# A change to a kernel

A Trainium2 kernel in raw Bass. Each change is traced through the code before it is run; then its result is given, and at the end why.

## The inputs

The reference program's inputs, by name, type and shape:

~~~text
L0_attn_a_x: float32 [4, 512, 512]
L0_attn_a_Wq: float32 [512, 512]
L0_attn_a_Wk: float32 [512, 128]
L0_attn_a_Wv: float32 [512, 128]
L0_attn_a_Wo: float32 [512, 512]
L0_attn_b_Wq: float32 [512, 512]
L0_attn_b_bq: float32 [512]
L0_attn_b_Wk: float32 [512, 512]
L0_attn_b_bk: float32 [512]
L0_attn_b_Wv: float32 [512, 512]
L0_attn_b_bv: float32 [512]
L0_attn_b_Wo: float32 [512, 512]
L0_attn_b_bo: float32 [512]
L0_ffn_gate_q: int32 [1376, 512]
L0_ffn_gate_scale: float32 [1376]
L0_ffn_gate_A: float32 [512, 32]
L0_ffn_gate_B: float32 [32, 1376]
L0_ffn_up_q: int32 [1376, 512]
L0_ffn_up_scale: float32 [1376]
L0_ffn_up_A: float32 [512, 32]
L0_ffn_up_B: float32 [32, 1376]
L0_ffn_down_q: int32 [512, 1376]
L0_ffn_down_scale: float32 [512]
L0_ffn_down_A: float32 [1376, 32]
L0_ffn_down_B: float32 [32, 512]
~~~

## The kernel

This version passes the check below. Parts that the changes do not touch are left out, as marked.

~~~python
from contextlib import ExitStack
import numpy as np
import concourse.bass as bass
from concourse import mybir
F32 = mybir.dt.float32
F32R = mybir.dt.float32r
BF16 = mybir.dt.bfloat16
F16 = mybir.dt.float16
I32 = mybir.dt.int32
ALU = mybir.AluOpType
ACT = mybir.ActivationFunctionType
AX_X = mybir.AxisListType.X
P = 128
BATCH, T, D = 4, 512, 512
NT = T // P
KD = D // P
HEADS, HD = 32, 16
KV_GQA = 8
ROPE_BASE = 500000.0
INTER, RANK = 1376, 32
NI = -(-INTER // P)
LAST = INTER - (NI - 1) * P
Q_ZERO, Q_STEP, LR_SCALE = 7.5, 0.005, 0.02
# ... lines 24 to 34 left out
    def __init__(self, sem, per_batch, credit=0):
        self.sem, self.per_batch, self.credit = sem, per_batch, credit
    def at(self, b, k):
        return b * self.per_batch + (k + self.credit)
class Phase:
    def __init__(self, nc):
        self.nc, self.held, self.stack = nc, [], ExitStack()
    def semaphore(self, name):
        self.held.append(self.stack.enter_context(self.nc.semaphore(name)))
# ... lines 44 to 46 left out
    def __exit__(self, *failed):
        if failed[0] is None:
            with self.nc.Block() as block:
                @block.sync
                def _(sp):
                    for s in self.held:
                        sp.sem_clear(s)
        self.stack.close()
class Ring:
    def __init__(self, ctx, phase, nc, name, uses, slots, columns):
# ... lines 57 to 60 left out
        self.filled = [Signal(phase.semaphore(f"{name}_psum{s}_filled"), count[s])
                       for s in range(self.slots)]
        self.freed = [Signal(phase.semaphore(f"{name}_psum{s}_freed"), count[s], 1)
# ... lines 64 to 82 left out
def constants(ctx, nc):
# ... lines 84 to 87 left out
    made = ctx.enter_context(nc.semaphore("constants_cleared"))
# ... lines 89 to 104 left out
class Norm:
    def __init__(self, ctx, phase, nc, name, identf, x_dram):
        sb = lambda n, s, d: ctx.enter_context(nc.sbuf_tensor(f"{name}_{n}", s, d))
        sem = lambda n: phase.semaphore(f"{name}_{n}")
        self.ring = Ring(ctx, phase, nc, f"{name}_norm", [f"X{t}" for t in range(NT)], 2, D)
        self.identf, self.x_dram = identf, x_dram
        self.x = sb("x", [P, NT, D], F32)
        self.xn = sb("xn", [P, 2, D], F32)
        self.xt = sb("xt", [P, 2, KD, T], F32R)
# ... lines 114 to 126 left out
    def load(self, sp, b, t, first=False):
        if not first:
            sp.wait_ge(self.normed.sem, self.normed.at(b, t + 1 - NT))
        sp.dma_start(self.x[:, t, :], self.x_dram[b, t]).then_inc(self.loaded[t].sem, 16)
    def setup(self, dve):
        dve.memset(self.power[:], -0.5)
    def statistics(self, dve, b, t):
# ... lines 134 to 139 left out
        dve.tensor_scalar(self.var[:, t:t + 1], self.mv[:, t, 1:2], EPS, None, ALU.add)\
# ... lines 141 to 145 left out
    def normalise(self, dve, b, t):
# ... lines 147 to 149 left out
        dve.tensor_scalar(self.xn[:, t % 2, :], self.x[:, t, :], self.mv[:, t, 0:1],
                          self.rstd[:, t:t + 1], ALU.subtract, ALU.mult).then_inc(self.normed.sem, 1)
    def transpose(self, pe, b, t):
        out = self.ring.take(pe, b, f"X{t}")
        pe.wait_ge(self.normed.sem, self.normed.at(b, t + 1))
        for f in range(KD):
            mm = pe.transpose(out[:, f * P:(f + 1) * P], self.xn[:, t % 2, f * P:(f + 1) * P],
                              self.identf[:])
        mm.then_inc(self.ring.is_filled(f"X{t}"), 1)
    def split_hi(self, act, b, t):
        src = self.ring.read(act, b, f"X{t}").rearrange("p (f t) -> p f t", f=KD)
        act.copy(self.xt[:, 0, :, t * P:(t + 1) * P], src).then_inc(self.hi_made.sem, 1)
    def split_lo(self, dve, b, t):
        src = self.ring.read(dve, b, f"X{t}").rearrange("p (f t) -> p f t", f=KD)
        dve.wait_ge(self.hi_made.sem, self.hi_made.at(b, t + 1))
        tok = slice(t * P, (t + 1) * P)
        dve.tensor_tensor(self.xt[:, 1, :, tok], src, self.xt[:, 0, :, tok].bitcast(F32), ALU.subtract)\
           .then_inc(self.ring.is_free(f"X{t}"), 1)
def passes(pe, out, pairs, start=True, stop=True):
    for i, (w, x) in enumerate(pairs):
        mm = pe.matmul(out, w, x, start=start and i == 0, stop=stop and i == len(pairs) - 1)
    return mm
class Timetable:
    SUB = 5
    def __init__(self, units, plan, head, n_parts):
        self.units, self.n_parts = units, n_parts
        self.cut = self.SUB * (PAIRS // units)
# ... lines 177 to 185 left out
        for pos, (b, s, i) in enumerate(body):
# ... lines 187 to 190 left out
        for q, x in enumerate(("C0", "C1", "C2", "C3", "O0", "O1", "O2", "O3")):
# ... lines 192 to 205 left out
class Banks:
    def __init__(self, phase, name, psum, n, table):
        self.psum, self.n, self.filled, self.freed, self.places, self.base = psum, n, [], [], {}, {}
        self.filled = [phase.semaphore(f"{name}_task_bank{i}_filled") for i in range(n)]
        self.freed = [phase.semaphore(f"{name}_task_bank{i}_freed") for i in range(n)]
        before = [0] * n
        for key, region, times in (("head", table.head, 1), ("body", table.body, BATCH - 1),
# ... lines 213 to 215 left out
            self.base[key] = (list(before), per)
            self.places[key] = {u: (i % n, i // n) for i, u in enumerate(names)}
# ... lines 218 to 244 left out
def attention(nc, phase, name, consts, x_dram, y_dram, w_dram, kv_heads, units, plan, head,
              rope_dram=None, bias_dram=None, biassel_dram=None):
    identf, identb, mask_qk, mask_kq = consts
# ... lines 248 to 250 left out
    NQ, NKV = HU * HD, KU * HD
    NU = NQ + 2 * NKV
    OO = units * NU
    WN = OO + D
# ... lines 255 to 258 left out
    EW = 512
    NPF = 5
    table = Timetable(units, plan, head, TPARTS)
    HI, LO = 0, 1
    SLOT_HI, SLOT_MID, Q_LO, K_LO = 2, 3, 5, 1
    with ExitStack() as ctx:
        sb = lambda n, s, d: ctx.enter_context(nc.sbuf_tensor(f"{name}_{n}", s, d))
        sem = lambda n: phase.semaphore(f"{name}_{n}")
# ... lines 267 to 269 left out
        banks = Banks(phase, name, ctx.enter_context(nc.psum_tensor(f"{name}_tasks", [P, 2, 512], F32)),
                      2, table)
        x = sb("x", [P, NT, D], F32)
        res = sb("res", [P, 2, D], F32)
        xt = sb("xt", [P, 2, KD, T], F32R)
        ct = sb("ct", [P, 2, KD, T], F32R)
        cx = sb("ctx", [P, NT, D], F32)
        w = sb("w", [P, 2, KD, WN], F32R)
# ... lines 278 to 299 left out
        if biased:
            biasraw, biashi = region[:, 2 * WN:2 * WN + D], region[:, 2 * WN + D:2 * WN + 2 * D]
            selraw = region[:, 2 * WN + 2 * D:2 * WN + 2 * D + (units + 1) * P + 1]
            bias = sb("bias", [P, D], F32R)
# ... lines 304 to 349 left out
        def stack_out(copy, eng, where, u, t, p):
            n = min(8, NST - 8 * p)
            src = banks.read(eng, where, ("T", u, t, p)).bitcast(BF16)[0:STK, 0:n * P]
            copy(stacks[0:STK, u % 2, 8 * p:8 * p + n, t * P:(t + 1) * P],
                 src.rearrange("p (h t) -> p h t", t=P)).then_inc(banks.is_free(where, ("T", u, t, p)), 1)
        if rope:
            MAXIMA_AT = ((1, ()), (1, ()), (2, (0, 1)), (2, (2, 3)), (2, (4, 5)))
        else:
            MAXIMA_AT = ((1, (4, 5)), (1, ()), (2, ()), (2, (0, 1)), (2, (2, 3)))
        FIRST = sum(len(ks) for ahead, ks in MAXIMA_AT if ahead == 2)
        TRANSPOSE_AT, ROWS_AT, VALUES_AT, FINISH_AT = 2, 3, 4, 0
        def following(region, b, s, ahead):
            if s + ahead < PAIRS:
                return b, s + ahead
            return (b + 1, s + ahead - PAIRS) if region is table.body else None
# ... lines 365 to 369 left out
        def whole(eng, part):
            part(table.head, ("head", 0), 0)
            with eng.Fori(0, BATCH - 1) as b:
                part(table.body, ("body", b), b)
            part(table.tail, ("tail", 0), BATCH - 1)
        @block.sync
        def _(sp):
            for i in range(2):
                sp.sem_inc(stored[i].sem, 16)
            for t in range(NT):
                sp.dma_start(x[:, t, :], x_dram[0, t]).then_inc(x_loaded[t].sem, 16)
            for f in range(KD):
                if f >= 2:
                    sp.wait_ge(w_lo_made, f - 1)
                sp.dma_start(wraw[:, f % 2, :], w_dram[:, f, :]).then_inc(w_loaded[f % 2], 16)
            if rope:
                sp.dma_start(trig[:].rearrange("p t a d -> p (t a d)"), rope_dram).then_inc(extra_loaded, 16)
            if biased:
                sp.wait_ge(bias_cleared, 1)
                sp.dma_start(biasraw[0:2 * (units + 1), :], bias_dram).then_inc(extra_loaded, 16)
                sp.dma_start(selraw, biassel_dram).then_inc(extra_loaded, 16)
            def next_tokens(b):
                for t in range(NT):
                    sp.wait_ge(xhi_made.sem, xhi_made.at(b, t + 1))
                    sp.dma_start(x[:, t, :], x_dram[b + 1, t]).then_inc(x_loaded[t].sem, 16)
            def residual(where, b):
                def load(t):
                    sp.wait_ge(stored[t % 2].sem, stored[t % 2].at(b, 16 * (t // 2)))
                    sp.dma_start(res[:, t % 2, :], x_dram[b, t]).then_inc(res_loaded[t % 2].sem, 16)
                load(0)
                load(1)
                for t in range(NT):
                    banks.emptied(sp, where, ("O", 0, t, 0))
                    sp.dma_start(y_dram[b, t], res[:, t % 2, :]).then_inc(stored[t % 2].sem, 16)
                    if t + 2 < NT:
                        load(t + 2)
            with sp.Fori(0, BATCH - 1) as b:
                next_tokens(b)
                residual(("body", b), b)
            residual(("tail", 0), BATCH - 1)
            for i in range(2):
                sp.wait_ge(stored[i].sem, stored[i].at(BATCH, 0))
        @block.gpsimd
        def _(pool):
            ones_rows = slice(MAXROW, ROWS)
# ... lines 415 to 420 left out
            def part(region, where, b0):
                for pos, step in enumerate(region[0]):
# ... lines 423 to 426 left out
                    for _, bb, u, t in table.started(region, pos, 3 if rope else 2, "P"):
# ... lines 428 to 430 left out
                        pool.tensor_tensor(staged[:, t, 0:HU, Q_LO, :], split_cols(r[:, 0:NQ]),
                                           staged[:, t, 0:HU, SLOT_MID, :], ALU.subtract)
                        pool.tensor_tensor(staged[:, t, HU:NST, K_LO, :], split_cols(r[:, NQ:NQ + NKV]),
                                           staged[:, t, HU:NST, SLOT_MID, :], ALU.subtract)
                        pool.tensor_tensor(v[:, u % 2, t, :, 2 * HD:3 * HD], split_cols(r[:, NQ + NKV:NU]),
                                           v[:, u % 2, t, :, HD:2 * HD], ALU.subtract)\
                            .then_inc(low_made.sem, 1)
                    if step is not None:
# ... lines 439 to 441 left out
                        cols = slice(i * EW, (i + 1) * EW)
                        sbk, nth = i % 3, SB[i % 3] * s + i // 3
                        pool.wait_ge(scores_freed[sbk].sem, scores_freed[sbk].at(b, nth + 1))
                        pool.tensor_tensor(pl[:, s % 2, cols], pf[:, n % NPF, :], ph[:, s % 2, cols],
                                           ALU.subtract).then_inc(plo_made.sem, 1)
            whole(pool, part)
        @block.scalar
        def _(act):
# ... lines 450 to 457 left out
            for f in range(KD):
                act.wait_ge(w_loaded[f % 2], 16 * (f // 2 + 1))
                act.copy(w[:, HI, f, :], wraw[:, f % 2, :]).then_inc(w_hi_made, 1)
            if biased:
                act.wait_ge(extra_loaded, 32)
                act.copy(biashi.bitcast(F32R), biasraw)
                act.copy(sel[:].rearrange("p a n -> p (a n)"), selraw[:, 0:(units + 1) * P])\
                   .then_inc(extra_hi, 1)
                act.wait_ge(extra_made, 1)
            act.wait_ge(w_lo_made, KD)
            def part(region, where, b0):
                for pos, step in enumerate(region[0]):
                    for _, u, t, p in table.turned(region, pos, 1):
                        if p % 2 == 1:
                            stack_out(act.copy, act, where, u, t, p)
                    for kind, bb, _, t in table.started(region, pos, 1, "X", "C"):
                        src = banks.read(act, where, (kind, 0, t, 0)).rearrange("p (f t) -> p f t", f=KD)
                        dst, made = (xt, xhi_made) if kind == "X" else (ct, chi_made)
                        act.copy(dst[:, HI, :, t * P:(t + 1) * P], src).then_inc(made.sem, 1)
                    for _, bb, u, t in table.started(region, pos, 1, "P"):
                        psum = banks.read(act, where, ("P", u, t, 0))
                        if not rope:
                            act.copy(staged[:, t, :, SLOT_HI, :], split_cols(psum[:, 0:NQ + NKV]))\
                               .then_inc(qk_hi.sem, 1)
                        act.copy(v[:, u % 2, t, :, 0:HD], split_cols(psum[:, NQ + NKV:NU]))\
                           .then_inc(v_hi.sem, 1)
                    if rope:
                        for _, bb, u, t in table.started(region, pos, 2, "P"):
                            k = u * NT + t
                            act.wait_ge(roped.sem, roped.at(b0 + bb, k + 1))
                            act.copy(staged[:, t, :, SLOT_HI, :], split_cols(rest[:, k % 2, 0:NQ + NKV]))\
                               .then_inc(qk_hi.sem, 1)
                    for _, bb, u, t in table.started(region, pos, 3 if rope else 2, "P"):
                        k = u * NT + t
                        act.wait_ge(qk_rest.sem, qk_rest.at(b0 + bb, k + 1))
                        act.copy(staged[:, t, :, SLOT_MID, :], split_cols(rest[:, k % 2, 0:NQ + NKV]))
                        banks.emptied(act, where, ("P", u, t, 0))
                        act.copy(v[:, u % 2, t, :, HD:2 * HD], split_cols(rest[:, k % 2, NQ + NKV:NU]))\
                           .then_inc(mid_made.sem, 1)
                    if step is not None:
# ... lines 498 to 501 left out
                        cols = slice(i * EW, (i + 1) * EW)
# ... lines 503 to 507 left out
                        act.activation(ph[:, s % 2, cols], scores[:, sbk, :], ACT.Exp, scale=0.25)\
# ... lines 509 to 511 left out
        def _(dve):
# ... lines 513 to 515 left out
            for f in range(KD):
                dve.wait_ge(w_hi_made, f + 1)
                dve.tensor_tensor(w[:, LO, f, :], wraw[:, f % 2, :], w[:, HI, f, :].bitcast(F32),
                                  ALU.subtract).then_inc(w_lo_made, 1)
            if biased:
                dve.wait_ge(extra_hi, 1)
                dve.scalar_tensor_tensor(out=bias[:], in0=biashi, scalar=selraw[:, (units + 1) * P:],
                                         in1=biasraw, op0=ALU.mult, op1=ALU.add).then_inc(extra_made, 1)
            if rope:
                dve.wait_ge(extra_loaded, 16)
            def statistics(b, t):
# ... lines 527 to 532 left out
                dve.tensor_scalar(var[:, t:t + 1], mv[:, t, 1:2], EPS, None, ALU.add)\
                   .then_inc(var_made.sem, 1)
            def normalise(b, t):
                dve.wait_ge(rstd_made.sem, rstd_made.at(b, t + 1))
                dve.tensor_scalar(x[:, t, :], x[:, t, :], mv[:, t, 0:1], rstd[:, t:t + 1],
                                  ALU.subtract, ALU.mult).then_inc(normed.sem, 1)
            def rotate(where, b, u, t):
# ... lines 540 to 546 left out
                for a in range(2):
                    half = slice(a * HD // 2, (a + 1) * HD // 2)
                    dve.tensor_tensor(ta[:, :, a, :], q[:, :, a, :],
                                      trig[:, t, 0:1, half].broadcast_to(shape), ALU.mult)
                    last = dve.tensor_tensor(tb[:, :, a, :], q[:, :, 1 - a, :],
                                             trig[:, t, 1:2, half].broadcast_to(shape), ALU.mult)
                last.then_inc(rope_products.sem, 1)
                dve.wait_ge(rope_products.sem, rope_products.at(b, k + 1))
                dve.tensor_tensor(rest[:, k % 2, 0:NQ + NKV], turned[:, 0, :], turned[:, 1, :],
                                  ALU.add).then_inc(roped.sem, 1)
            def remainder(where, b, u, t):
                k = u * NT + t
                dst = rest[:, k % 2, 0:NQ + NKV]
                if rope:
                    src = dst
# ... lines 562 to 565 left out
                dve.tensor_tensor(split_cols(dst), split_cols(src), staged[:, t, :, SLOT_HI, :],
                                  ALU.subtract).then_inc(qk_rest.sem, 1)
            def value_remainder(where, b, u, t):
                k = u * NT + t
                src = banks.read(dve, where, ("P", u, t, 0))[:, NQ + NKV:NU]
                dve.tensor_tensor(split_cols(rest[:, k % 2, NQ + NKV:NU]), split_cols(src),
                                  v[:, u % 2, t, :, 0:HD], ALU.subtract)\
# ... lines 573 to 594 left out
            def split_max(b, s):
# ... lines 596 to 599 left out
                dve.tensor_tensor(nr, nm, np_[:, :, :, 0], ALU.subtract).then_inc(nmax_chain.sem, 1)
# ... lines 601 to 603 left out
                dve.tensor_tensor(np_[:, :, :, 2], nr, np_[:, :, :, 1], ALU.subtract)\
# ... lines 605 to 611 left out
            def finish(b, s):
# ... lines 613 to 615 left out
                dve.tensor_reduce(osum[:], a[:, :, 0:3 * HD].rearrange("p g (s d) -> p g d s", s=3),
                                  AX_X, ALU.add)
                dve.reciprocal(rden[:, s % 2, :], a[:, :, 3 * HD]).then_inc(av_read.sem, 1)
                dve.wait_ge(av_read.sem, av_read.at(b, s + 1))
                dst = cx[:, :, 2 * s * HD:(2 * s + 2) * HD].rearrange("p t (h d) -> p t h d", d=HD)
# ... lines 621 to 623 left out
                dve.tensor_tensor(dst, src, rd, ALU.mult).then_inc(ctx_made.sem, 1)
            def part(region, where, b0):
                for pos, step in enumerate(region[0]):
                    if step is not None:
# ... lines 628 to 631 left out
                        ahead, ks = MAXIMA_AT[i]
                        if (after := following(region, b, s, ahead)) is not None:
# ... lines 634 to 646 left out
                    for kind, bb, _, t in table.started(region, pos, 1, "X", "C"):
                        src = banks.read(dve, where, (kind, 0, t, 0)).rearrange("p (f t) -> p f t", f=KD)
                        dst, made = (xt, xhi_made) if kind == "X" else (ct, chi_made)
                        dve.wait_ge(made.sem, made.at(b0 + bb, t + 1))
                        tok = slice(t * P, (t + 1) * P)
                        dve.tensor_tensor(dst[:, LO, :, tok], src, dst[:, HI, :, tok].bitcast(F32),
                                          ALU.subtract).then_inc(banks.is_free(where, (kind, 0, t, 0)), 1)
                    for _, bb, _, t in table.started(region, pos, 1, "O"):
                        y = banks.read(dve, where, ("O", 0, t, 0))
                        dve.wait_ge(res_loaded[t % 2].sem, res_loaded[t % 2].at(b0 + bb, 16 * (t // 2 + 1)))
                        dve.tensor_tensor(res[:, t % 2, :], y, res[:, t % 2, :], ALU.add)\
# ... lines 658 to 685 left out
        def _(pe):
            THREE = ((HI, HI), (LO, HI), (HI, LO))
            pe.wait_ge(ones_set, 2)
            pe.wait_ge(shift_set, 1)
            def project(out, src, t, c0, n, bias_row):
                tok = slice(t * P, (t + 1) * P)
                pairs = [(src[:, a, f, tok], w[:, c, f, c0:c0 + n]) for f in range(KD) for a, c in THREE]
                if biased:
                    pairs.append((sel[:, bias_row, :], bias[:, 0:n]))
                return passes(pe, out, pairs)
# ... lines 696 to 730 left out
            def values(b, s, rows_out):
# ... lines 732 to 735 left out
                for qt in range(NT):
                    for i in range(2):
# ... lines 738 to 744 left out
                        mm = passes(pe, av[:, c:c + 3 * HD + 1], pairs)
                mm.then_inc(av_made.sem, 1)
            def transposes(where, b, kind, t):
# ... lines 748 to 753 left out
                for f in range(KD):
                    mm = pe.transpose(out[:, f * P:(f + 1) * P], src[:, t, f * P:(f + 1) * P], identf[:])
                mm.then_inc(banks.is_filled(where, (kind, 0, t, 0)), 1)
            def part(region, where, b0):
                for pos, step in enumerate(region[0]):
                    if step is not None:
# ... lines 760 to 764 left out
                        ahead, ks = MAXIMA_AT[i]
                        if (after := following(region, b, s, ahead)) is not None:
# ... lines 767 to 773 left out
                    for kind, bb, u, t in table.started(region, pos, 0, "X", "C", "P", "O"):
# ... lines 775 to 777 left out
                        elif kind == "P":
                            out = banks.take(pe, where, ("P", u, t, 0))
                            if u == 0:
                                if region is table.head and t == 0:
                                    pe.wait_ge(w_lo_made, KD)
# ... lines 783 to 785 left out
                            project(out[:, 0:NU], xt, t, u * NU, NU, u)\
                                .then_inc(banks.is_filled(where, ("P", u, t, 0)), 1)
                        else:
                            out = banks.take(pe, where, ("O", 0, t, 0))
                            banks.all_emptied(pe, where, [("C", 0, t, 0)], take=("O", 0, t, 0))
                            project(out, ct, t, OO, D, units)\
# ... lines 792 to 802 left out
                    if step is None:
                        if region is table.head and region[0][pos + 1] is not None:
                            banks.all_emptied(pe, where, [("T", 0, t, p)
                                                          for t in range(NT) for p in range(TPARTS)])
                            for k in range(6):
                                max_scores(0, 0, k)
                            max_transposes(0, 0)
                            for k in range(FIRST):
                                max_scores(0, 1, k)
# ... lines 812 to 818 stand in the diff
    for n in range(NI):
        uses += [f"G{n}", f"U{n}"]
    uses += ["Y0", "DA"] + [f"Y{t}" for t in range(1, NT)]
    HI, LO = 0, 1
    RAWS = 3
    with ExitStack() as ctx:
        sb = lambda n, s, d: ctx.enter_context(nc.sbuf_tensor(f"{name}_{n}", s, d))
        sem = lambda n: phase.semaphore(f"{name}_{n}")
# ... lines 827 to 833 stand in the diff
        res = res.rearrange("p (t d) -> p t d", t=NT)
        scales = sb("scales", [P, 2, NI], F32)
        dscale = sb("dscale", [P, D], F32)
        xa_raw = sb("xa_raw", [P, KD * 2 * RANK], F32)
        xa = sb("xa", [P, 2, KD, 2 * RANK], F32R)
        da_raw = sb("da_raw", [P, NI * RANK], F32)
        da = sb("da", [P, 2, NI, RANK], F32R)
        lr_b = [sb(f"{k}_b", [3 * RANK, c], F32R) for k, c in (("gate", INTER), ("up", INTER), ("down", D))]
        lr_x = [sb(f"{k}_x", [3 * RANK, T], F32R) for k in ("gate", "up", "down")]
        ht = sb("ht", [P, 2, NI, T], F32R)
        work = sb("work", [P, 11 * T], F32)
        gate = work[:, 0:T]
        scaled, sig, upv, hid, ysum = (
            work[:, (2 * i + 1) * T:(2 * i + 3) * T].rearrange("p (a t) -> p a t", a=2) for i in range(5))
        raw_loaded = [sem(f"raw{i}_loaded") for i in range(RAWS)]
        res_loaded = [Signal(sem(f"res{t}_loaded"), 16) for t in range(NT)]
# ... lines 850 to 855 stand in the diff
        b_scaled, b_hi, b_made = sem("b_scaled"), sem("b_hi"), sem("b_made")
        cleared = sem("cleared")
        lrx_hi = Signal(sem("lowrank_hi"), 2)
        p1_scaled = Signal(sem("scaled"), 2 * NI)
        silu_made = Signal(sem("silu_made"), NI)
        hid_made = Signal(sem("hid_made"), NI)
        hid_hi = Signal(sem("hid_hi"), NI)
        hid_lo = Signal(sem("hid_lo"), NI, 2)
        y_part = Signal(sem("y_part"), 2 * NT)
        def rows(n):
# ... lines 866 to 875 stand in the diff
        B_LO = (2, 1, 2)
        STATS_AT, NORMALISE_AT = 1, 6
        block = ctx.enter_context(nc.Block())
        @block.sync
        def _(sp):
# ... lines 881 to 898 stand in the diff
                    for t in range(NT):
                        norm.load(sp, b + 1, t)
                for t in range(NT):
                    sp.wait_ge(stored[t].sem, stored[t].at(b, 0))
                    sp.dma_start(res[:, t, :], x_dram[b, t]).then_inc(res_loaded[t].sem, 16)
                for t in range(NT):
                    ring.emptied(sp, b, f"Y{t}")
                    sp.dma_start(y_dram[b, t], res[:, t, :]).then_inc(stored[t].sem, 16)
            with sp.Fori(0, BATCH - 1) as b:
                batch(b, True)
            batch(BATCH - 1, False)
            for t in range(NT):
                sp.wait_ge(stored[t].sem, stored[t].at(BATCH, 0))
        @block.gpsimd
        def _(pool):
            for t in range(NT):
                norm.root(pool, 0, t)
            def batch(b, ahead):
                for n in range(NI):
                    r = rows(n)
                    pool.wait_ge(hid_hi.sem, hid_hi.at(b, n + 1))
                    pool.tensor_tensor(ht[0:r, LO, n, :], hid[0:r, n % 2, :], ht[0:r, HI, n, :].bitcast(F32),
                                       ALU.subtract).then_inc(hid_lo.sem, 1)
                    if ahead and STATS_AT <= n < STATS_AT + NT:
                        norm.root(pool, b + 1, n - STATS_AT)
            with pool.Fori(0, BATCH - 1) as b:
                batch(b, True)
            batch(BATCH - 1, False)
        @block.scalar
        def _(act):
            ring.give_credits(act)
            norm.ring.give_credits(act)
# ... lines 931 to 943 stand in the diff
                    for r in range(3):
                        if r != X_LO[j]:
                            last = act.copy(lr_x[j][r * RANK:(r + 1) * RANK, :], src)
# ... lines 947 to 952 stand in the diff
                    if n >= 1:
                        ring.emptied(act, b, f"{'GU'[j]}{n - 1}")
                    act.activation(scaled[0:r, j, :], src, ACT.Identity, scale=scales[0:r, j, n:n + 1])\
                       .then_inc(p1_scaled.sem, 1)
                def silu(n):
                    r = rows(n)
                    ring.emptied(act, b, f"G{n}")
                    act.activation(sig[0:r, n % 2, :], gate[0:r, :], ACT.Silu).then_inc(silu_made.sem, 1)
                def hidden_hi(n):
                    r = rows(n)
                    act.wait_ge(hid_made.sem, hid_made.at(b, n + 1))
                    act.copy(ht[0:r, HI, n, :], hid[0:r, n % 2, :]).then_inc(hid_hi.sem, 1)
                for n in range(NI + 1):
                    if n < NI:
                        scale(n, 0)
                        scale(n, 1)
                        silu(n)
                    if n >= 1:
                        hidden_hi(n - 1)
                if ahead:
                    norm.split_hi(act, b + 1, 0)
                    norm.split_hi(act, b + 1, 1)
                lowrank_hi("DA", 2, 0).then_inc(lrx_hi.sem, 1)
                if ahead:
                    norm.split_hi(act, b + 1, 2)
                    norm.split_hi(act, b + 1, 3)
            with act.Fori(0, BATCH - 1) as b:
                batch(b, True)
            batch(BATCH - 1, False)
        @block.vector
        def _(dve):
            norm.setup(dve)
            for t in range(NT + 1):
                if t < NT:
                    norm.statistics(dve, 0, t)
                if t >= 1:
                    norm.normalise(dve, 0, t - 1)
# ... lines 990 to 1017 stand in the diff
                    return dve.tensor_tensor(lr_x[j][X_LO[j] * RANK:(X_LO[j] + 1) * RANK, :], src,
                                             lr_x[j][hi:hi + RANK, :].bitcast(F32), ALU.subtract)
                dve.wait_ge(lrx_hi.sem, lrx_hi.at(b, 1))
                lowrank_lo("A", 0, 0)
                lowrank_lo("A", 1, 1).then_inc(ring.is_free("A"), 1)
                def add_lowrank(n, j):
# ... lines 1024 to 1028 left out
                    dst = gate[0:r, :] if j == 0 else upv[0:r, n % 2, :]
                    dve.tensor_tensor(dst, src, scaled[0:r, j, :], ALU.add)\
                       .then_inc(ring.is_free(f"{'GU'[j]}{n}"), 1)
                def hidden(n):
                    r = rows(n)
                    dve.wait_ge(silu_made.sem, silu_made.at(b, n + 1))
                    ring.emptied(dve, b, f"U{n}")
# ... lines 1036 to 1042 stand in the diff
                    if n >= 1:
                        hidden(n - 1)
                    if ahead and STATS_AT <= n < STATS_AT + NT:
                        norm.statistics(dve, b + 1, n - STATS_AT)
                    if ahead and NORMALISE_AT <= n < NORMALISE_AT + 2:
                        norm.normalise(dve, b + 1, n - NORMALISE_AT)
                if ahead:
                    for t in (0, 1):
                        norm.split_lo(dve, b + 1, t)
                        norm.normalise(dve, b + 1, t + 2)
                dve.wait_ge(lrx_hi.sem, lrx_hi.at(b, 2))
                lowrank_lo("DA", 2, 0).then_inc(ring.is_free("DA"), 1)
                if ahead:
                    norm.split_lo(dve, b + 1, 2)
                    norm.split_lo(dve, b + 1, 3)
                for t in range(NT):
                    y = ring.read(dve, b, f"Y{t}")
                    dve.tensor_tensor(ysum[:, t % 2, :], y[:, 0:D], dscale[:], ALU.mult)\
                       .then_inc(y_part.sem, 1)
                    dve.wait_ge(y_part.sem, y_part.at(b, 2 * t + 1))
                    dve.wait_ge(res_loaded[t].sem, res_loaded[t].at(b, 16))
                    dve.tensor_tensor(res[:, t, :], ysum[:, t % 2, :], res[:, t, :], ALU.add)\
                       .then_inc(y_part.sem, 1)
# ... lines 1066 to 1072 stand in the diff
        def _(pe):
# ... lines 1074 to 1098 stand in the diff
                    tok = slice(t * P, (t + 1) * P)
                    for n in ks:
                        if t == 0:
                            pe.wait_ge(hid_lo.sem, hid_lo.at(b, n + 1))
                        r = rows(n)
                        passes(pe, out[:, 0:D], [(ht[0:r, c, n, tok], dcodes[0:r, n, :]) for c in (HI, LO)],
                               start=n == 0, stop=n == NI - 1)
                def down_lowrank(out, t):
                    passes(pe, out[:, D:2 * D], [(lr_x[2][:, t * P:(t + 1) * P], lr_b[2][:])])\
                        .then_inc(ring.is_filled(f"Y{t}"), 1)
# ... lines 1109 to 1120 stand in the diff
                    .then_inc(ring.is_filled("DA"), 1)
                y1 = ring.take(pe, b, "Y1")
                down(y1, 1, range(NI))
                ring.emptied(pe, b, "DA")
                down_lowrank(y0, 0)
                down_lowrank(y1, 1)
                for t in range(2, NT):
# ... lines 1128 to 1141 stand in the diff
        with Phase(nc) as phase:
            ffn(nc, phase, "f1", consts, mid[0], mid[1], *feed)
        with Phase(nc) as phase:
            attention(nc, phase, "ab", consts, mid[1], mid[2], d["wb"], HEADS, UNITS_B, PLAN_B, HEAD_B,
                      bias_dram=d["bias"], biassel_dram=d["biassel"])
        with Phase(nc) as phase:
            ffn(nc, phase, "f2", consts, mid[2], d["y"], *feed)
# ... lines 1149 to 1154 left out
OUTPUT = [(j, "C", -1, 0, t) for t, j in enumerate((5, 6, 7, 8))]
PLAN_A = timed(
    *[(j, "P", 0, 1, t) for t, j in enumerate((4, 10, 15, 20))], *OUTPUT,
    *[(j, "T", 0, 1, t) for t, j in enumerate((11, 17, 22, 27))],
    *[(j, "O", -1, 0, t) for t, j in enumerate((14, 19, 24, 29))],
    *[(j, "X", 1, 0, t) for t, j in enumerate((43, 44, 45, 46))],
    *[(j, "P", 1, 0, t) for t, j in enumerate((48, 52, 56, 60))],
    *[(j, "T", 1, 0, t) for t, j in enumerate((54, 58, 62, 66))],
)
PLAN_B = timed(
    *[(20 * (u - 1) + j, "P", 0, u, t) for u in range(1, 4) for t, j in enumerate((4, 5, 6, 7))],
    *OUTPUT,
    *[(20 * (u - 1) + j, "T", 0, u, t) for u in range(1, 4) for t, j in enumerate((8, 9, 10, 11))],
    *[(j, "O", -1, 0, t) for t, j in enumerate((13, 14, 15, 16))],
    *[(j, "X", 1, 0, t) for t, j in enumerate((53, 54, 55, 56))],
    *[(60 + j, "P", 1, 0, t) for t, j in enumerate((4, 5, 6, 7))],
    *[(60 + j, "T", 1, 0, t) for t, j in enumerate((8, 9, 10, 11))],
# ... lines 1172 to 1176 left out
)
def kernel(**inputs):
    import concourse.bacc as bacc
    from concourse.bass_utils import run_bass_kernel_spmd
    a = {k.removeprefix("L0_"): np.asarray(v) for k, v in inputs.items()}
    def by_feature(w):
# ... lines 1183 to 1188 stand in the diff
    trig = np.stack([np.concatenate([cos, cos], 1), np.concatenate([-sin, sin], 1)], 1)
    trig = trig.reshape(NT, P, 2 * HD).transpose(1, 0, 2).reshape(P, -1)
    n_rows = UNITS_B + 1
    biassel = np.zeros((P, n_rows * P + 1), np.float32)
    for j in range(n_rows):
        biassel[2 * j:2 * j + 2, j * P:(j + 1) * P] = 1.0
    biassel[1:2 * n_rows:2, -1] = -1.0
    def by_unit(q, k, v, units):
        parts = [np.split(m, units, axis=-1) for m in (q, k, v)]
# ... lines 1198 to 1200 left out
    bias = by_unit(*[a[f"attn_b_b{k}"] for k in "qkv"], UNITS_B)
    bias = [np.pad(np.concatenate(bias[3 * u:3 * u + 3]), (0, D - 3 * D // UNITS_B)) for u in range(UNITS_B)]
    arrays = {
        "x": a["attn_a_x"].reshape(BATCH, NT, P, D),
        "wa": by_feature(np.concatenate(by_unit(*wa[:3], UNITS_A) + [wa[3]], 1)),
        "wb": by_feature(np.concatenate(by_unit(*wb[:3], UNITS_B) + [wb[3]], 1)),
# ... lines 1207 to 1223 stand in the diff
    for key, v in arrays.items():
        v = np.ascontiguousarray(v)
        feed[f"in_{key}"] = v
        d[key] = nc.dram_tensor(f"in_{key}", v.shape, mybir.dt.from_np(v.dtype), kind="ExternalInput").ap()
    d["y"] = nc.dram_tensor("out_y", (BATCH, NT, P, D), F32, kind="ExternalOutput").ap()
    program(nc, d)
    r = run_bass_kernel_spmd(nc, [feed], core_ids=[0])
    return r.results[0]["out_y"].reshape(BATCH, T, D)
~~~

## The check

Each version is built for the chip and then run in the instruction-level simulator with its race detector on. The run must end, and the outputs must be finite and agree with the reference within bounds. A version can fail by a data race, a semaphore race, a deadlock, NaN or inf, wrong values, a read of memory that it has not written, or a refusal by the build. The simulator fills memory that was never written with NaN and refuses most reads of bytes that still belong to an earlier tile.

## Change 1, to the kernel above

~~~diff
--- before.py
+++ after.py
@@ -812,7 +812,7 @@
                         if region is table.tail and region[0][pos - 1] is not None:
                             values(b0, PAIRS - 1, False)
             whole(pe, part)
-def ffn(nc, phase, name, consts, x_dram, y_dram, gate_dram, up_dram, down_dram, scales_dram, dscale_dram, xa_dram,
+def ffn(nc, phase, name, consts, x_dram, y_dram, codes_dram, down_dram, scales_dram, dscale_dram, xa_dram,
         gb_dram, ub_dram, da_dram, db_dram):
     identf = consts[0]
     uses = ["A"]
@@ -827,7 +827,7 @@
         ring = Ring(ctx, phase, nc, name, uses, 3, 2 * T)
         norm = Norm(ctx, phase, nc, name, identf, x_dram)
         xt = norm.xt
-        codes = sb("codes", [P, 2, KD, INTER], F32R)
+        codes = sb("codes", [P, NI, 2, KD, P], F32R)
         dcodes = sb("dcodes", [P, NI, D], F32R)
         raw = sb("raw", [P, RAWS, INTER], I32)
         res = raw[:].rearrange("p i n -> p (i n)").bitcast(F32)[:, 0:NT * D]
@@ -850,6 +850,7 @@
         stored = [Signal(sem(f"y{t}_stored"), 16, 16) for t in range(NT)]
         raw_used = sem("raw_used")
         small_loaded = sem("small_loaded")
+        xa_loaded, xa_hi, xa_made = sem("xa_loaded"), sem("xa_hi"), sem("xa_made")
         b_loaded = sem("b_loaded")
         small_hi = sem("small_hi")
         small_made = sem("small_made")
@@ -866,10 +867,10 @@
             return P if n < NI - 1 else LAST
         def lr_raw(j):
             return work[0:3 * RANK, (0, INTER, 2 * INTER)[j]:(INTER, 2 * INTER, 2 * INTER + D)[j]]
-        early_chunks = [(codes[:, j, f, :], src[:, f, :]) for f in range(KD)
-                        for j, src in ((0, gate_dram), (1, up_dram))]
-        chunks = early_chunks + [(dcodes[:, n:min(n + 2, NI), :].rearrange("p n d -> p (n d)"),
-                                  down_dram[:, n * D:min(n + 2, NI) * D]) for n in range(0, NI, 2)]
+        chunks = [(codes[:, n].rearrange("p j f i -> p (j f i)"), codes_dram[:, n, :]) for n in range(NI)]
+        chunks += [(dcodes[:, n:min(n + 2, NI), :].rearrange("p n d -> p (n d)"),
+                    down_dram[:, n * D:min(n + 2, NI) * D]) for n in range(0, NI, 2)]
+        FIRST_CHUNKS = 2
         def raw_chunk(i):
             return raw[:, i % RAWS, 0:chunks[i][1].shape[1]]
         X_LO = (1, 2, 1)
@@ -881,18 +882,20 @@
             for t in range(NT):
                 sp.sem_inc(stored[t].sem, 16)
                 norm.load(sp, 0, t, first=True)
+            sp.dma_start(xa_raw[:], xa_dram).then_inc(xa_loaded, 16)
+            def load_chunk(i):
+                if i >= RAWS:
+                    sp.wait_ge(raw_used, i - RAWS + 1)
+                sp.dma_start(raw_chunk(i), chunks[i][1]).then_inc(raw_loaded[i % RAWS], 16)
+            load_chunk(0)
+            load_chunk(1)
+            for j, (d, c2) in enumerate(((gb_dram, INTER), (ub_dram, INTER), (db_dram, D))):
+                sp.dma_start(lr_raw(j)[:, 0:c2], d).then_inc(b_loaded, 16)
             sp.dma_start(scales[:].rearrange("p a n -> p (a n)"), scales_dram).then_inc(small_loaded, 16)
             sp.dma_start(dscale[:], dscale_dram.broadcast_to([P, D])).then_inc(small_loaded, 16)
-            sp.dma_start(xa_raw[:], xa_dram).then_inc(small_loaded, 16)
             sp.dma_start(da_raw[:], da_dram).then_inc(small_loaded, 16)
-            for r in range(3):
-                q = slice(r * RANK, (r + 1) * RANK)
-                for j, (d, c2) in enumerate(((gb_dram, INTER), (ub_dram, INTER), (db_dram, D))):
-                    sp.dma_start(lr_raw(j)[q, 0:c2], d).then_inc(b_loaded, 16)
-            for i, (_, src) in enumerate(chunks):
-                if i >= RAWS:
-                    sp.wait_ge(raw_used, i - RAWS + 1)
-                sp.dma_start(raw_chunk(i), src).then_inc(raw_loaded[i % RAWS], 16)
+            for i in range(2, len(chunks)):
+                load_chunk(i)
             sp.wait_ge(raw_used, len(chunks))
             def batch(b, ahead):
                 if ahead:
@@ -931,13 +934,14 @@
             for t in range(NT):
                 norm.split_hi(act, 0, t)
             act.sem_inc(hid_lo.sem, 2)
-            act.wait_ge(small_loaded, 64)
-            act.copy(xa[:, HI].rearrange("p f r -> p (f r)"), xa_raw[:])
-            act.copy(da[:, HI].rearrange("p f r -> p (f r)"), da_raw[:]).then_inc(small_hi, 1)
+            act.wait_ge(xa_loaded, 16)
+            act.copy(xa[:, HI].rearrange("p f r -> p (f r)"), xa_raw[:]).then_inc(xa_hi, 1)
             act.wait_ge(b_scaled, 3)
             for j in range(3):
                 c = lr_b[j].shape[1]
                 act.copy(lr_b[j][:], lr_raw(j)[:, 0:c]).then_inc(b_hi, 1)
+            act.wait_ge(small_loaded, 48)
+            act.copy(da[:, HI].rearrange("p f r -> p (f r)"), da_raw[:]).then_inc(small_hi, 1)
             def batch(b, ahead):
                 def lowrank_hi(use, j, q):
                     src = ring.read(act, b, use)[q * RANK:(q + 1) * RANK, 0:T]
@@ -947,6 +951,7 @@
                     return last
                 lowrank_hi("A", 0, 0)
                 lowrank_hi("A", 1, 1).then_inc(lrx_hi.sem, 1)
+                act.wait_ge(small_made, 1)
                 def scale(n, j):
                     r = rows(n)
                     src = ring.read(act, b, f"{'GU'[j]}{n}")[0:r, 0:T]
@@ -990,28 +995,32 @@
                     if t >= 2:
                         norm.split_lo(dve, 0, t - 2)
             norm.split_lo(dve, 0, NT - 1)
-            dve.wait_ge(b_loaded, 9 * 16)
+            def convert(i):
+                dve.wait_ge(raw_loaded[i % RAWS], 16 * (i // RAWS + 1))
+                dve.tensor_scalar(chunks[i][0], raw_chunk(i), -Q_ZERO, None, ALU.add).then_inc(raw_used, 1)
+            dve.wait_ge(xa_hi, 1)
+            dve.tensor_tensor(xa[:, LO].rearrange("p f r -> p (f r)"), xa_raw[:],
+                              xa[:, HI].rearrange("p f r -> p (f r)").bitcast(F32), ALU.subtract)\
+               .then_inc(xa_made, 1)
+            for i in range(FIRST_CHUNKS):
+                convert(i)
+            dve.wait_ge(b_loaded, 3 * 16)
             for j in range(3):
                 c = lr_b[j].shape[1]
                 dve.tensor_scalar(lr_raw(j)[:, 0:c], lr_raw(j)[:, 0:c], LR_SCALE, None, ALU.mult)\
                    .then_inc(b_scaled, 1)
-            dve.wait_ge(small_hi, 1)
-            dve.tensor_tensor(xa[:, LO].rearrange("p f r -> p (f r)"), xa_raw[:],
-                              xa[:, HI].rearrange("p f r -> p (f r)").bitcast(F32), ALU.subtract)
-            dve.tensor_tensor(da[:, LO].rearrange("p f r -> p (f r)"), da_raw[:],
-                              da[:, HI].rearrange("p f r -> p (f r)").bitcast(F32), ALU.subtract)
-            dve.tensor_scalar(scales[:], scales[:], Q_STEP, None, ALU.mult)
-            dve.tensor_scalar(dscale[:], dscale[:], Q_STEP, None, ALU.mult).then_inc(small_made, 1)
             for j in range(3):
                 c = lr_b[j].shape[1]
                 q = slice(B_LO[j] * RANK, (B_LO[j] + 1) * RANK)
                 dve.wait_ge(b_hi, j + 1)
                 dve.tensor_tensor(lr_b[j][q, :], lr_raw(j)[q, 0:c], lr_b[j][q, :].bitcast(F32),
                                   ALU.subtract).then_inc(b_made, 1)
-            for i, (dst, _) in enumerate(chunks):
-                dve.wait_ge(raw_loaded[i % RAWS], 16 * (i // RAWS + 1))
-                dve.tensor_scalar(dst, raw_chunk(i), -Q_ZERO, None, ALU.add).then_inc(raw_used, 1)
-            def batch(b, ahead):
+            dve.wait_ge(small_hi, 1)
+            dve.tensor_tensor(da[:, LO].rearrange("p f r -> p (f r)"), da_raw[:],
+                              da[:, HI].rearrange("p f r -> p (f r)").bitcast(F32), ALU.subtract)
+            dve.tensor_scalar(scales[:], scales[:], Q_STEP, None, ALU.mult)
+            dve.tensor_scalar(dscale[:], dscale[:], Q_STEP, None, ALU.mult).then_inc(small_made, 1)
+            def batch(b, ahead, first=False):
                 def lowrank_lo(use, j, q):
                     src = ring.read(dve, b, use)[q * RANK:(q + 1) * RANK, 0:T]
                     hi = q * RANK
@@ -1036,7 +1045,10 @@
                     dve.wait_ge(hid_lo.sem, hid_lo.at(b, n - 1))
                     dve.tensor_tensor(hid[0:r, n % 2, :], sig[0:r, n % 2, :], upv[0:r, n % 2, :], ALU.mult)\
                        .then_inc(hid_made.sem, 1)
+                left = list(range(FIRST_CHUNKS, len(chunks))) if first else []
                 for n in range(NI + 1):
+                    for i in left[n * len(left) // NI:(n + 1) * len(left) // NI] if n < NI else ():
+                        convert(i)
                     if n < NI:
                         add_lowrank(n, 0)
                         add_lowrank(n, 1)
@@ -1066,7 +1078,8 @@
                     dve.wait_ge(y_part.sem, y_part.at(b, 2 * t + 2))
                     dve.tensor_tensor(res[:, t, :], y[:, D:2 * D], res[:, t, :], ALU.add)\
                        .then_inc(ring.is_free(f"Y{t}"), 1)
-            with dve.Fori(0, BATCH - 1) as b:
+            batch(0, True, True)
+            with dve.Fori(1, BATCH - 1) as b:
                 batch(b, True)
             batch(BATCH - 1, False)
         @block.tensor
@@ -1074,25 +1087,27 @@
             THREE = ((HI, HI), (LO, HI), (HI, LO))
             for t in range(NT):
                 norm.transpose(pe, 0, t)
-            pe.wait_ge(small_made, 1)
-            def batch(b, ahead):
+            pe.wait_ge(xa_made, 1)
+            def batch(b, ahead, first=False):
                 out = ring.take(pe, b, "A")
                 for t in (2, 3):
                     norm.ring.emptied(pe, b, f"X{t}")
                 passes(pe, out[0:2 * RANK, 0:T], [(xa[:, a, f, :], xt[:, c, f, :])
                                                   for f in range(KD) for a, c in THREE])\
                     .then_inc(ring.is_filled("A"), 1)
-                pe.wait_ge(raw_used, len(early_chunks))
-                pe.wait_ge(b_made, 3)
                 for n in range(NI):
                     r = rows(n)
                     cols = slice(n * P, n * P + r)
                     for j in range(2):
                         out = ring.take(pe, b, f"{'GU'[j]}{n}")
-                        passes(pe, out[0:r, 0:T], [(codes[:, j, f, cols], xt[:, c, f, :])
+                        if first and j == 0:
+                            pe.wait_ge(raw_used, n + 1)
+                        passes(pe, out[0:r, 0:T], [(codes[:, n, j, f, 0:r], xt[:, c, f, :])
                                                    for f in range(KD) for c in (HI, LO)])
                         if n == 0 and j == 0:
                             ring.emptied(pe, b, "A")
+                            if first:
+                                pe.wait_ge(b_made, 3)
                         passes(pe, out[0:r, T:2 * T], [(lr_b[j][:, cols], lr_x[j][:])])\
                             .then_inc(ring.is_filled(f"{'GU'[j]}{n}"), 1)
                 def down(out, t, ks):
@@ -1109,12 +1124,15 @@
                 if ahead:
                     norm.transpose(pe, b + 1, 0)
                     norm.transpose(pe, b + 1, 1)
-                pe.wait_ge(raw_used, len(chunks))
+                if first:
+                    pe.wait_ge(raw_used, len(chunks))
                 y0 = ring.take(pe, b, "Y0")
                 down(y0, 0, range(NI))
                 if ahead:
                     norm.transpose(pe, b + 1, 2)
                     norm.transpose(pe, b + 1, 3)
+                if first:
+                    pe.wait_ge(small_made, 1)
                 out = ring.take(pe, b, "DA")
                 passes(pe, out[0:RANK, 0:T], [(da[0:rows(n), a, n, :], ht[0:rows(n), c, n, :])
                                               for n in range(NI) for a, c in THREE])\
@@ -1128,14 +1146,15 @@
                     out = ring.take(pe, b, f"Y{t}")
                     down(out, t, range(NI))
                     down_lowrank(out, t)
-            with pe.Fori(0, BATCH - 1) as b:
+            batch(0, True, True)
+            with pe.Fori(1, BATCH - 1) as b:
                 batch(b, True)
             batch(BATCH - 1, False)
 def program(nc, d):
     with ExitStack() as ctx:
         mid = [nc.dram_tensor(f"mid{i}", (BATCH, NT, P, D), F32, kind="Internal").ap() for i in range(3)]
         consts = constants(ctx, nc)
-        feed = [d[n] for n in ("gate_q", "up_q", "down_q", "scales", "dscale", "xa", "gb", "ub", "da", "db")]
+        feed = [d[n] for n in ("codes_q", "down_q", "scales", "dscale", "xa", "gb", "ub", "da", "db")]
         with Phase(nc) as phase:
             attention(nc, phase, "aa", consts, d["x"], mid[0], d["wa"], KV_GQA, UNITS_A, PLAN_A, HEAD_A,
                       rope_dram=d["trig"])
@@ -1183,6 +1202,9 @@
         n = -(-w.shape[0] // P)
         w = np.pad(w, ((0, n * P - w.shape[0]), (0, 0)))
         return np.ascontiguousarray(w.reshape(n, P, -1).transpose(1, 0, 2))
+    def by_output(*ws):
+        ws = [np.pad(w, ((0, NI * P - INTER), (0, 0))).reshape(NI, P, KD, P) for w in ws]
+        return np.stack(ws).transpose(4, 1, 0, 3, 2).reshape(P, NI, 2 * KD * P)
     inv = (1.0 / np.float32(ROPE_BASE) ** (np.arange(0, HD, 2, dtype=np.float32) / np.float32(HD)))
     freqs = np.arange(T, dtype=np.float32)[:, None] * inv.astype(np.float32)[None]
     cos, sin = np.cos(freqs).astype(np.float32), np.sin(freqs).astype(np.float32)
@@ -1207,17 +1229,16 @@
         "trig": trig,
         "bias": np.repeat(np.stack(bias + [a["attn_b_bo"]]), 2, axis=0),
         "biassel": biassel,
-        "gate_q": by_feature(a["ffn_gate_q"].T),
-        "up_q": by_feature(a["ffn_up_q"].T),
+        "codes_q": by_output(a["ffn_gate_q"], a["ffn_up_q"]),
         "down_q": by_feature(a["ffn_down_q"].T).reshape(P, -1),
         "scales": np.concatenate([by_feature(a[f"ffn_{k}_scale"][:, None])[:, :, 0]
                                   for k in ("gate", "up")], 1),
         "dscale": a["ffn_down_scale"].reshape(1, D),
         "xa": by_feature(np.concatenate([a["ffn_gate_A"], a["ffn_up_A"]], 1)).reshape(P, -1),
-        "gb": a["ffn_gate_B"],
-        "ub": a["ffn_up_B"],
+        "gb": np.tile(a["ffn_gate_B"], (3, 1)),
+        "ub": np.tile(a["ffn_up_B"], (3, 1)),
         "da": by_feature(a["ffn_down_A"]).reshape(P, -1),
-        "db": a["ffn_down_B"],
+        "db": np.tile(a["ffn_down_B"], (3, 1)),
     }
     nc = bacc.Bacc("TRN2", target_bir_lowering=False, num_devices=1)
     feed, d = {}, {}
~~~

### Trace

1. Hunks in order.
 - `ffn` signature: `gate_dram, up_dram` become `codes_dram`.
 - `codes` becomes `[P, NI, 2, KD, P]` F32R.
 - New semaphores `xa_loaded`, `xa_hi`, `xa_made`.
 - `chunks` is rebuilt per output block n; `FIRST_CHUNKS = 2`.
 - Sync: `xa_raw` first, chunks 0 and 1, three B loads, the small loads, then chunks 2 onward through `load_chunk`.
 - Scalar: `xa` hi, then B hi, then `da` hi; `batch` gains `act.wait_ge(small_made, 1)`.
 - Vector: `convert(i)`; two chunks before the batches, the rest inside the `n` loop of `batch(0, True, True)`; `Fori` starts at 1.
 - Tensor: waits on `xa_made`, `raw_used`, `b_made`, `small_made`, most under `first`; batch 0 peeled.
 - Host: `by_output`, `codes_q`, tiled `gb`, `ub`, `db`.

2. Shapes. NI = ceil(1376/128) = 11 and LAST = 1376 - 1280 = 96. `chunks` has 11 code blocks plus `range(0, 11, 2)`, six down blocks, so 17. A code block is 2·4·128 = 1024 columns; a down block is 1024, the last 512. All fit the 1376-column raw slot. `by_output` stacks to (j, n, i, f, p); `transpose(4, 1, 0, 3, 2)` gives (p, n, j, f, i), which matches `codes[:, n].rearrange("p j f i -> p (j f i)")`. PE reads `codes[:, n, j, f, 0:r]`, 128 features by r outputs. The layout closes.

3. Tiled B: `np.tile(.., (3, 1))` gives 96 rows, and `lr_raw(j)` has 3·RANK = 96 rows. Three DMAs at 16 each give 48, and `dve.wait_ge(b_loaded, 3 * 16)` asks for all of it. The full total leaves no partial count to be mistaken. `small_loaded` likewise: `scales`, `dscale`, `da_raw` make 48. `xa_loaded` has one DMA and a wait of 16.

4. Space. `codes` grows from 2·4·1376·4 = 44032 to 11·2·4·128·4 = 45056 bytes per partition. Printed buffers: codes 45056, dcodes 22528, raw 16512, scales 88, dscale 2048, xa_raw 1024, xa 2048, da_raw 1408, da 2816, lr_b 13056, lr_x 6144, ht 45056, work 22528, norm x 8192, xn 4096, xt 16384. The sum is 208984. The Trainium skill's SBUF page gives about 208 KiB usable, so about 3,800 bytes are left for the constants and the small norm tiles, whose sizes are left out. `identf` needs 512 for a 128×128 fp32 identity. This cannot be closed either way; it stays a residual risk.

5. Set-up waits. Could the prologue lock? SP issues `xa_raw`, chunks 0 and 1 (both below RAWS, no wait), B, and the small loads without any wait. ACT: `xa_loaded` 16, `xa_hi`; DVE: `xa_hi`, writes `xa[:, LO]`, `xa_made`. DVE then converts chunks 0 and 1 (`raw_used` = 2), waits for 48, scales B (`b_scaled` = 3). ACT waits for 3 and makes three `b_hi`; DVE consumes each in turn. ACT then makes `da` hi and `small_hi`; DVE answers with `small_made`. No cycle.

6. Is `work` overwritten while B is still read there? `lr_raw` spans columns 0 to 3264, overlapping `gate`, `scaled`, `sig` and part of `upv`. ACT's first `scaled` write follows `act.wait_ge(small_made, 1)`, whose increment sits after the B remainder reads on the Vector queue. The first `gate` write adds in that `scaled` block, so it follows ACT's write through `p1_scaled`. PE's `lr_b` read follows `pe.wait_ge(b_made, 3)`. Closed.

7. PE against the conversions: at n it waits for `raw_used` ≥ n + 1 before reading `codes[:, n]`. On DVE, `left = [2..16]`, 15 entries; the slice at n is `n*15//11` to `(n+1)*15//11`. Trip n = 0 takes left[0:1] (chunk 2), n = 1 takes left[1:2] (chunk 3), n = 2 takes left[2:4] (chunks 4, 5), n = 5 takes left[6:8] (chunks 8, 9), and n = 10 takes left[13:15] (chunks 15, 16). So `raw_used` is 3 after n = 0, 4 after n = 1, 17 only in trip 10. PE's need of 1, 2, 3 is ahead-satisfied in every trip. That pair closes.

8. What does DVE need besides chunks in those trips? The context lines read `if ahead and STATS_AT <= n < STATS_AT + NT:` then `norm.statistics(dve, b + 1, n - STATS_AT)`. STATS_AT is 1 and `batch(0, True, True)` has `ahead` true. So trip n = 1 runs `statistics(dve, 1, 0)`, on the tokens of batch 1, tile 0.

9. Who loads those tokens, and when? Only `norm.load`: `sp.dma_start(self.x[:, t, :], self.x_dram[b, t]).then_inc(self.loaded[t].sem, 16)`. The first-time loads are batch 0. The load for b + 1 is in SP's `batch`, `norm.load(sp, b + 1, t)`, which stands after the retained `sp.wait_ge(raw_used, len(chunks))`, that is `raw_used` ≥ 17. SP is a single instruction stream, so it cannot pass that wait.

10. Hand run. DVE reaches the end of trip 1 with `raw_used` = 4. SP's `load_chunk(i)` asks for `raw_used` ≥ i - 2: chunk 6 needs 4 and goes, chunk 7 needs 5 and stalls. DVE now waits for `loaded[0]` of batch 1. With 16 increments per batch, that is 32 against 16 posted. The fifth conversion comes in trip 2, behind this wait. SP waits on DVE for `raw_used`, and DVE waits on SP for the load.

11. Does `statistics` really wait on the load? Its first lines (134 to 139) are left out. It produces `self.mv[:, t, 1:2]`, the variance of tile t, so it has to read `x` of batch 1; a version without the wait would race with the DMA instead. `loaded[t]` exists as a per-tile semaphore and the printed Norm methods contain no other wait on it. Could another engine break the cycle? `raw_used` is incremented only in `convert` on DVE, and `x` of batch 1 only by SP. Neither can be supplied elsewhere.

12. Why the earlier code ran: all conversions stood before DVE's `batch`, so `raw_used` reached the full count before any `statistics(b + 1)`. Moving them into the loop while SP's wait stayed ahead of its loads creates the cycle.

13. Remaining places. `res` aliases `raw`, and its loads still follow the full `raw_used` wait, so that overlap is safe, though never reached. Batch 1 onward in the `Fori` has no convert and no `first` waits; counts use `b` from 1 to BATCH - 2, which matches the other engines' totals.

14. Forecast: the cycle between SP at `load_chunk(7)` (`raw_used` ≥ 5) and DVE in `statistics(dve, 1, 0)` is met on every schedule in the first FFN, after all of its set-up has run cleanly. The unsummed few KiB of space is the only earlier competitor. The run is expected to stop in a deadlock.

Verdict before the run: it deadlocks (chance of passing: 3 in 100).

### Result

The version deadlocked.

~~~text
DeadlockException: Deadlock detected!
simulate(): machine quiescent with 26 timeline(s) still parked — deadlock:
  core 0 I-8074: parked on SemWait { wait: SyncWait { sync_type: semaphore, id: 189, ant_name: Some("f1_raw_used"), wait_mode: sem_ge_imm, wait_value: Some(5), wait_reg: None }, receive_overhead_ns: 0 }
  core 0 I-8225: parked on SemWait { wait: SyncWait { sync_type: semaphore, id: 205, ant_name: Some("f1_hid_hi"), wait_mode: sem_ge_reg, wait_value: None, wait_reg: Some("Pool_tmp_8222") }, receive_overhead_ns: 35 }
  core 0 I-8385: parked on SemWait { wait: SyncWait { sync_type: semaphore, id: 162, ant_name: Some("f1_psum2_freed"), wait_mode: sem_ge_reg, wait_value: None, wait_reg: Some("Activation_tmp_8380") }, receive_overhead_ns: 8 }
  core 0 I-8751: parked on SemWait { wait: SyncWait { sync_type: semaphore, id: 167, ant_name: Some("f1_x0_loaded"), wait_mode: sem_ge_imm, wait_value: Some(32), wait_reg: None }, receive_overhead_ns: 7 }
  core 0 I-9610: parked on SemWait { wait: SyncWait { sync_type: semaphore, id: 162, ant_name: Some("f1_psum2_freed"), wait_mode: sem_ge_imm, wait_value: Some(3), wait_reg: None }, receive_overhead_ns: 29 }
[cut]
~~~

## Trying a fix

Steps 8 to 10 found this fault. The parked SP wait is `f1_raw_used` for 5, from `load_chunk(7)`; the Vector wait is `f1_x0_loaded` for 32, likely in `statistics(dve, 1, 0)`. The repair has to issue batch 1's token loads before any chunk wait that needs trip 2, and issue them only once.

~~~diff
--- before.py
+++ after.py
@@ -895,4 +895,6 @@
             sp.dma_start(dscale[:], dscale_dram.broadcast_to([P, D])).then_inc(small_loaded, 16)
             sp.dma_start(da_raw[:], da_dram).then_inc(small_loaded, 16)
+            for t in range(NT):
+                norm.load(sp, 1, t)
             for i in range(2, len(chunks)):
                 load_chunk(i)
@@ -908,5 +910,6 @@
                     ring.emptied(sp, b, f"Y{t}")
                     sp.dma_start(y_dram[b, t], res[:, t, :]).then_inc(stored[t].sem, 16)
-            with sp.Fori(0, BATCH - 1) as b:
+            batch(0, False)
+            with sp.Fori(1, BATCH - 1) as b:
                 batch(b, True)
             batch(BATCH - 1, False)
~~~

The early loads wait only for `normed` of batch 0, which DVE reaches before any chunk conversion, so SP cannot be held there. Peeling SP's batch 0 keeps one load per tile and batch, and `res` still follows the full `raw_used` wait. No space is added. The remaining risk is an ordering fault later in the first FFN, hidden so far by the deadlock; the recounted waits show none. Chance of passing: 87 in 100.

The patched version passed the check.

The pass confirms that early loads of batch 1 break the cycle, in both FFN phases, which share `ffn`. The patched version was not run on a chip. It cures the fault and keeps every part of the change. It adds one ordering: chunk 2, which has no `raw_used` wait, is now issued only after the `normed` waits of `norm.load(sp, 1, t)`. That these count batch 0's normalisations rests on left-out lines, so it is likely.

## Why change 1 failed

An engine's stream blocks at its own wait, so a load that stands behind a wait cannot supply what the awaited engine needs first. This is in the code: before the change Vector finished all conversions ahead of its `batch`.

A chip would hang too, since the Trainium skill's page on debugging hangs lists an unsatisfiable set of semaphore waits as a cause.

The trace in hindsight. Steps 8 to 10 decided it, and their counts recount correctly. Step 4's total of 208984 recounts correctly as well.

Step 11 inferred a load wait in left-out lines 134 to 139. I-8751 shows a parked wait for `f1_x0_loaded` at 32, as step 10 forecast. The message names neither its engine nor its line, so its place in `statistics` remains an inference. Step 4 left the space open; the build succeeded, so that doubt is settled. Step 5's clean prologue is borne out, as Vector reached trip 1. The trace named no second fault, and the patched version showed none.

To carry over. When one-time work that feeds a loader's semaphore is moved from before a loop into its trips, list every other wait in those trips and check that the loader can issue what each needs with only the increments made so far.
